# A change to a kernel

A Trainium2 kernel in Tile for eight cores. Each change is traced through the code before it is run; then its result is given, and at the end why.

## The inputs

The reference program's inputs, by name, type and shape, before any split over the cores:

~~~text
x: bfloat16 [64, 256, 256]
adj: bfloat16 [64, 256, 256]
L0_gnn_w_se: bfloat16 [3, 256]
L0_gnn_b_se: bfloat16 [3]
L0_gnn_conv1_w: bfloat16 [256, 256, 1]
L0_gnn_bn1_g: bfloat16 [256]
L0_gnn_bn1_b: bfloat16 [256]
L0_gnn_bn1_m: bfloat16 [256]
L0_gnn_bn1_v: bfloat16 [256]
L0_gnn_conv2_w: bfloat16 [256, 256, 17]
L0_gnn_bn2_g: bfloat16 [256]
L0_gnn_bn2_b: bfloat16 [256]
L0_gnn_bn2_m: bfloat16 [256]
L0_gnn_bn2_v: bfloat16 [256]
L0_gnn_w_msg: bfloat16 [256, 256]
L0_gnn_b_msg: bfloat16 [256]
L0_gnn_w_ih: bfloat16 [768, 512]
L0_gnn_b_ih: bfloat16 [768]
L0_gnn_w_hh: bfloat16 [768, 256]
L0_gnn_b_hh: bfloat16 [768]
L1_gnn_W_rel: bfloat16 [256, 256]
L1_gnn_b_rel: bfloat16 [256]
L1_gnn_W_root: bfloat16 [256, 256]
L1_gnn_ln_gamma: bfloat16 [256]
L1_gnn_ln_beta: bfloat16 [256]
~~~

## The kernel

This version passes the check below.

~~~python
from concourse import mybir, bass
from concourse.libnrt import PhysicalAddress, get_dma_mask_from_physical, logical_to_physical_core_id
from concourse.masks import make_identity
FP = mybir.dt.float32
BF = mybir.dt.bfloat16
I32 = mybir.dt.int32
ACT = mybir.ActivationFunctionType
OP = mybir.AluOpType
NB = 8
G = 4
EPS = 1e-5
def input_shard_spec():
    ax = ("core_a", "core_b", "hbm")
    return {"x": (ax, None, None), "adj": (ax, None, None)}
def kernel(tc, ins, outs):
    nc = tc.nc
    out = outs[0]
    groups = [list(range(8))]
    from contextlib import ExitStack
    es = ExitStack()
    with es:
        cst = es.enter_context(tc.sbuf_pool(name="cst", bufs=1))
        wk = es.enter_context(tc.sbuf_pool(name="wk", bufs=2))
        ps = es.enter_context(tc.psum_pool(name="ps", bufs=4))
        tmp_es = ExitStack()
        tmp = tmp_es.enter_context(tc.sbuf_pool(name="tmp", bufs=1))
        def mmt(shape, dt=FP):
            return ps.tile(shape, dt, name="mm", tag="mm", bufs=8)
        def cvt(shape):
            return mmt(shape)
        ident = cst.tile([128, 128], BF, name="ident")
        make_identity(nc, ident[:])
        xn = cst.tile([128, NB, 2, 256], BF, name="xn")
        an = tmp.tile([128, NB, 2, 256], BF, name="an")
        def load_nodes(eng, dst, src, b0, b1):
            eng.dma_start(out=dst[:, b0:b1].rearrange("q b t d -> q b (t d)"),
                          in_=src[b0:b1].rearrange("b (q t) d -> q b (t d)", t=2))
        def load_rows(eng, w, nt, cols, name):
            t = tmp.tile([128, nt, cols], BF, name=name)
            eng.dma_start(out=t[:], in_=w.rearrange("(t p) c -> p t c", p=128))
            return t
        prow = [cst.tile([16, 128], BF, name=f"prow{i}") for i in range(2)]
        pre = ["L0_gnn_"] * 10 + ["L1_gnn_"] * 2
        names = ["bn1_g", "bn1_b", "bn1_m", "bn1_v", "bn2_g", "bn2_b", "bn2_m", "bn2_v",
                 "b_ih", "b_hh", "ln_gamma", "ln_beta"]
        def load_params(eng, which, i):
            r = 0
            for n in which:
                src = ins[pre[n] + names[n]]
                k = src.shape[0] // 128
                eng.dma_start(out=prow[i][r:r + k, :], in_=src.rearrange("(k p) -> k p", p=128))
                r += k
        c2n = tmp.tile([128, 2, 256 * 17], BF, name="c2n")
        sen = cst.tile([3, 256], BF, name="sen")
        bse = cst.tile([128, 3], BF, name="bse")
        bmsg = cst.tile([128, 256], BF, name="bmsg")
        brel = cst.tile([128, 256], BF, name="brel")
        nc.vector.memset(bmsg[:], 0.0)
        nc.vector.memset(brel[:], 0.0)
        E = mybir.EngineType
        with tc.manual_schedule(engines={E.SP, E.Activation}):
            load_nodes(nc.sync, xn, ins["x"], 0, 2)
            load_params(nc.scalar, range(8), 0)
            c1n = load_rows(nc.sync, ins["L0_gnn_conv1_w"].rearrange("o i k -> o (i k)"), 2, 256, "c1n")
            load_nodes(nc.sync, xn, ins["x"], 2, 4)
            msn = load_rows(nc.sync, ins["L0_gnn_w_msg"], 2, 256, "msn")
            load_nodes(nc.sync, an, ins["adj"], 0, 4)
            c2src = ins["L0_gnn_conv2_w"].rearrange("(t p) i k -> t p (i k)", p=128)
            nc.sync.dma_start(out=c2n[:, 0, :], in_=c2src[0])
            nc.sync.dma_start(out=c2n[:, 1, :], in_=c2src[1])
            nc.gpsimd.dma_start(out=sen[:], in_=ins["L0_gnn_w_se"][:, :])
            nc.gpsimd.dma_start(out=bmsg[0:1, :], in_=ins["L0_gnn_b_msg"].rearrange("(o d) -> o d", o=1))
            nc.gpsimd.dma_start(out=bse[:], in_=ins["L0_gnn_b_se"][:].partition_broadcast(128))
            load_nodes(nc.sync, xn, ins["x"], 4, 8)
            load_nodes(nc.sync, an, ins["adj"], 4, 8)
            ihn = load_rows(nc.sync, ins["L0_gnn_w_ih"], 6, 512, "ihn")
            hhn = load_rows(nc.sync, ins["L0_gnn_w_hh"], 6, 256, "hhn")
            reln = load_rows(nc.sync, ins["L1_gnn_W_rel"], 2, 256, "reln")
            rootn = load_rows(nc.sync, ins["L1_gnn_W_root"], 2, 256, "rootn")
            load_params(nc.gpsimd, range(8, 12), 1)
            nc.gpsimd.dma_start(out=brel[0:1, :], in_=ins["L1_gnn_b_rel"].rearrange("(o d) -> o d", o=1))
        one_row = cst.tile([128, 128], BF, name="one_row")
        nc.vector.memset(one_row[:], 0.0)
        nc.vector.memset(one_row[0:1, :], 1.0)
        nident = cst.tile([128, 128], BF, name="nident")
        nc.vector.tensor_scalar_mul(nident[:], ident[:], -1.0)
        ones_c = cst.tile([128, 1], BF, name="ones_c")
        nc.vector.memset(ones_c[:], 1.0)
        def rsqrt(out_, v, n):
            t = wk.tile([128, n], FP, name="nt", tag=f"nt{n}", bufs=2)
            nc.vector.tensor_scalar(out_.bitcast(I32), v.bitcast(I32), -0.5, 1597463007.0, OP.mult, OP.add)
            for _ in range(3):
                nc.vector.tensor_mul(t[:], out_, out_)
                nc.vector.scalar_tensor_tensor(t[:], t[:], -0.5, v, OP.mult, OP.mult)
                nc.vector.scalar_tensor_tensor(out_, t[:], 1.5, out_, OP.add, OP.mult)
        pc = cst.tile([128, 32], FP, name="pc")
        bns = cst.tile([128, 8], FP, name="bns")
        gb = cst.tile([128, 8], FP, name="gb")
        def params_bn():
            pp = mmt([128, 16], BF)
            nc.tensor.transpose(pp[:], prow[0][:], ident[0:16, 0:16])
            nc.vector.tensor_copy(pc[:, 0:16], pp[:])
            tmp4 = cst.tile([128, 4], FP, name="tmp4")
            for k in range(2):
                nc.vector.tensor_scalar_add(tmp4[:, 2 * k:2 * k + 2], pc[:, 8 * k + 6:8 * k + 8], EPS)
            rs4 = cst.tile([128, 4], FP, name="rs4")
            rsqrt(rs4[:], tmp4[:], 4)
            for k in range(2):
                nc.vector.tensor_mul(bns[:, 2 * k:2 * k + 2], rs4[:, 2 * k:2 * k + 2], pc[:, 8 * k:8 * k + 2])
                nc.vector.tensor_mul(tmp4[:, 2 * k:2 * k + 2], bns[:, 2 * k:2 * k + 2], pc[:, 8 * k + 4:8 * k + 6])
                nc.vector.tensor_sub(bns[:, 4 + 2 * k:6 + 2 * k], pc[:, 8 * k + 2:8 * k + 4], tmp4[:, 2 * k:2 * k + 2])
        def params_rest():
            pp = mmt([128, 16], BF)
            nc.tensor.transpose(pp[:], prow[1][:], ident[0:16, 0:16])
            nc.vector.tensor_copy(pc[:, 16:32], pp[:])
            nc.vector.tensor_add(gb[:, 0:4], pc[:, 16:20], pc[:, 22:26])
            nc.vector.tensor_scalar_mul(gb[:, 0:4], gb[:, 0:4], 0.5)
            nc.vector.tensor_scalar_mul(gb[:, 4:6], pc[:, 26:28], 0.5)
            nc.vector.tensor_copy(gb[:, 6:8], pc[:, 20:22])
        evac_n = [0]
        def evac(dst, src, eng=None):
            evac_n[0] += 1
            if eng is nc.vector or (eng is None and evac_n[0] % 2):
                nc.vector.tensor_copy(dst, src)
            else:
                nc.scalar.copy(dst, src)
        xT = cst.tile([128, 2, NB, 256], BF, name="xT")
        aT = cst.tile([128, 2, NB, 256], BF, name="aT")
        def transpose_nodes(dst, src, b, strided):
            p = mmt([128, 2, 2, 2, 128], BF)
            for bb in range(2):
                for t in range(2):
                    for k in range(2):
                        if strided:
                            s = src[:, b + bb, t, k:256:2]
                        else:
                            s = src[:, b + bb, t, k * 128:(k + 1) * 128]
                        nc.tensor.transpose(p[:, k, bb, t, :], s, ident[:])
            evac(dst[:, :, b:b + 2, :], p[:].rearrange("p k b t n -> p k b (t n)"), nc.vector)
        def transpose_w(dst, src, nt, nk):
            per = max(1, 8 // nt)
            for k0 in range(0, nk, per):
                kn = min(per, nk - k0)
                p = mmt([128, per, nt, 128], BF)
                for k in range(kn):
                    for t in range(nt):
                        nc.tensor.transpose(p[:, k, t, :], src[:, t, (k0 + k) * 128:(k0 + k + 1) * 128], ident[:])
                evac(dst[:, k0:k0 + kn, :], p[:, 0:kn].rearrange("p k t n -> p k (t n)"))
                yield
        c1T = cst.tile([128, 2, 256], BF, name="c1T")
        msT = cst.tile([128, 2, 256], BF, name="msT")
        seT = cst.tile([128, 2, 3], BF, name="seT")
        flt = wk.tile([128, 37, 2, 256], BF, name="flt", tag="flt", bufs=1)
        w2 = flt[:, 0:17]
        f12, f21, f23, f32_, f22 = [flt[:, 17 + 4 * j:21 + 4 * j] for j in range(5)]
        w16 = w2[:, 16]
        def taps(k):
            return w2[:, k:k + 13:4]
        def direct(k, n):
            return [w2[:, k + 4 * j] for j in range(n)]
        def comb(f, five):
            return [f[:, j] for j in range(4)] + ([w16] if five else [])
        filt = {(1, 1): direct(0, 5), (1, 2): comb(f12, True), (1, 3): direct(2, 4),
                (2, 1): comb(f21, True), (2, 2): comb(f22, True), (2, 3): comb(f23, False),
                (3, 1): direct(1, 4), (3, 2): comb(f32_, False), (3, 3): direct(3, 4)}
        def prep_conv2():
            c2v = c2n[:].rearrange("p t (i k) -> p t i k", k=17)
            for ot in range(2):
                nc.vector.tensor_scalar(c2n[:, ot, :], c2n[:, ot, :], bns[:, 2 + ot:3 + ot], None, OP.mult)
                for k0 in (0, 2, 1, 3, 16):
                    nk = 4 if k0 < 4 else 1
                    p = mmt([128, 4, 2, 128], BF)
                    for j in range(nk):
                        for it in range(2):
                            nc.tensor.transpose(p[:, j, it, :], c2v[:, ot, it * 128:(it + 1) * 128, k0 + 4 * j], ident[:])
                    evac((taps(k0) if nk == 4 else w2[:, 16:17])[:, :, :, ot * 128:(ot + 1) * 128], p[:, 0:nk])
                    if ot == 1 and k0 == 2:
                        nc.vector.tensor_add(f12[:], taps(0), taps(2))
                    yield
            nc.gpsimd.tensor_add(f32_[:], taps(1), taps(3))
            nc.vector.tensor_add(f21[:], taps(0), taps(1))
            nc.vector.tensor_add(f23[:], taps(2), taps(3))
            nc.vector.tensor_add(f22[:], f21[:], f23[:])
        ihT = cst.tile([128, 4, 768], BF, name="ihT")
        hhT = cst.tile([128, 2, 768], BF, name="hhT")
        relw = cst.tile([128, 2, 256], BF, name="relw")
        rootw = cst.tile([128, 2, 256], BF, name="rootw")
        crow = cst.tile([128, 4, 256], BF, name="crow")
        def prep_rest():
            params_rest()
            yield
            yield from transpose_w(hhT, hhn, 6, 2)
            yield from transpose_w(ihT, ihn, 6, 4)
            for k in range(2):
                nc.vector.tensor_scalar(relw[:, k, :], reln[:, k, :], pc[:, 28 + k:29 + k], None, OP.mult)
                nc.vector.tensor_scalar(rootw[:, k, :], rootn[:, k, :], pc[:, 28 + k:29 + k], None, OP.mult)
            bsel = tmp.tile([128, 2, 2, 128], BF, name="bsel")
            nc.gpsimd.memset(bsel[:], 0.0)
            osel = tmp.tile([128, 128], BF, name="osel")
            nc.gpsimd.memset(osel[:], 0.0)
            nc.gpsimd.memset(crow[:], 0.0)
            for q in range(4):
                for k in range(2):
                    nc.gpsimd.tensor_copy(bsel[:, 0, k, 32 * q + 13:32 * q + 14], pc[:, 30 + k:31 + k])
                    nc.gpsimd.tensor_copy(bsel[:, 1, k, 32 * q + 14:32 * q + 15], pc[:, 30 + k:31 + k])
                nc.gpsimd.memset(osel[0:1, 32 * q + 14:32 * q + 15], 1.0)
            yield
            pcr = mmt([128, 256])
            for k in range(2):
                nc.tensor.matmul(pcr[:], bsel[:, 0, k, :], reln[:, k, :], start=(k == 0), stop=False)
                nc.tensor.matmul(pcr[:], bsel[:, 1, k, :], rootn[:, k, :], start=False, stop=False)
            nc.tensor.matmul(pcr[:], osel[:], brel[:], start=False, stop=True)
            for q in range(4):
                nc.vector.tensor_copy(crow[32 * q:32 * q + 32, q, :], pcr[32 * q:32 * q + 32, :])
            yield
        xcv = cst.tile([128, 2, NB, 256], BF, name="xcv")
        xnm = cst.tile([128, 2, NB, 256], BF, name="xnm")
        hp = [cst.tile([128, 2, G, 4, 68], BF, name=f"hp{g}") for g in range(NB // G)]
        lrTs = {}
        sqs = {}
        def conv1(g, first=False):
            b0 = g * G
            h = hp[g]
            nc.gpsimd.memset(h[:, :, :, :, 0:2], 0.0)
            nc.gpsimd.memset(h[:, :, :, :, 66:68], 0.0)
            for b in range(b0, b0 + G, 2):
                transpose_nodes(xT, xn, b, False)
                yield
            if first:
                yield from transpose_w(c1T, c1n, 2, 2)
                params_bn()
                yield from transpose_w(msT, msn, 2, 2)
                psp = mmt([128, 2, 4], BF)
                for k in range(2):
                    nc.tensor.transpose(psp[:, k, 0:3], sen[:, k * 128:(k + 1) * 128], ident[0:3, 0:3])
                nc.vector.tensor_copy(seT[:], psp[:, :, 0:3])
                yield
            for b in range(b0, b0 + G, 2):
                for ot in range(2):
                    p = mmt([128, 512])
                    for k in range(2):
                        nc.tensor.matmul(p[:], c1T[:, k, ot * 128:(ot + 1) * 128], xT[:, k, b:b + 2, :],
                                         start=(k == 0), stop=(k == 1))
                    nc.scalar.activation(h[:, ot, b - b0:b - b0 + 2, :, 2:66].rearrange("p b (t e) m -> p (b t) e m", e=2),
                                         p[:].rearrange("p (x m e) -> p x e m", e=2, m=64), ACT.Relu,
                                         bias=bns[:, 4 + ot:5 + ot], scale=bns[:, ot:ot + 1])
                yield
        def seqs(g, u):
            h = hp[g]
            sq = sqs.setdefault(g, {})
            P = [h[:, :, :, c, :].rearrange("p i b m -> p (i b) m") for c in (0, 2, 1, 3)]
            ve, po = nc.vector, nc.gpsimd
            def seq(name, a, bb, la, lb, n, eng, tag=None):
                s = wk.tile([128, 2, G, 68], BF, name="s" + name, tag="s" + (tag or name), bufs=1)
                v = s[:].rearrange("p i b m -> p (i b) m")
                eng.tensor_sub(v[:, :, 0:n], a[:, :, la:la + n], bb[:, :, lb:lb + n])
                sq[name] = s
                return v
            if u == 1:
                d = seq("d01", P[0], P[1], 0, 0, 68, ve, "d")
                v2 = seq("12", P[2], P[3], 0, 0, 68, ve)
                seq("11", d, v2, 0, 0, 68, ve)
                seq("13", d, v2, 1, 0, 67, po)
            elif u == 3:
                d = seq("d12", P[1], P[2], 0, 0, 68, po, "d")
                v2 = seq("32", P[3], P[0], 0, 1, 67, ve)
                seq("31", d, v2, 0, 0, 67, ve)
                seq("33", d, v2, 1, 0, 67, po)
            else:
                sq["22"] = h[:, :, :, 3, :]
                seq("21", P[1], P[3], 0, 0, 68, po)
                seq("23", P[1], P[3], 1, 0, 67, po)
        def message(g):
            b0 = g * G
            ve, po = nc.vector, nc.gpsimd
            lr = wk.tile([128, 2, 2, G, 32], BF, name="lr", tag="lr", bufs=2)
            nc.gpsimd.memset(lr[:], 0.0)
            sp = mmt([128, 2, G, 4])
            for t in range(2):
                for b in range(G):
                    for k in range(2):
                        nc.tensor.matmul(sp[:, t, b, 0:3], xT[:, k, b0 + b, t * 128:(t + 1) * 128], seT[:, k, :],
                                         start=(k == 0), stop=(k == 1))
            s32 = wk.tile([128, 2 * G, 4], FP, name="sml", tag="sml", bufs=2)
            spv = sp[:].rearrange("p t b c -> p (t b) c")
            nc.vector.tensor_tensor(s32[:, :, 0:3], spv[:, :, 0:3],
                                    bse[:].unsqueeze(1).to_broadcast([128, 2 * G, 3]), OP.add)
            yield
            L = lr[:, 0].rearrange("p t b c -> p (t b) c")
            R = lr[:, 1].rearrange("p t b c -> p (t b) c")
            po.tensor_copy(R[:, :, 0:3], s32[:, :, 0:3])
            po.tensor_copy(R[:, :, 6:9], s32[:, :, 0:3])
            po.tensor_sub(R[:, :, 3:6], s32[:, :, 0:3], R[:, :, 0:3])
            po.tensor_scalar_mul(L[:, :, 0:3], R[:, :, 0:3], -2.0)
            po.tensor_scalar_mul(L[:, :, 3:6], R[:, :, 0:3], -2.0)
            po.tensor_scalar_mul(L[:, :, 6:9], R[:, :, 3:6], -2.0)
            ss = wk.tile([128, 2 * G, 4], FP, name="ss", tag="ss", bufs=2)
            ve.tensor_mul(ss[:, :, 0:3], s32[:, :, 0:3], s32[:, :, 0:3])
            ve.tensor_reduce(ss[:, :, 3:4], ss[:, :, 0:3], mybir.AxisListType.X, OP.add)
            ve.tensor_copy(L[:, :, 9:10], ss[:, :, 3:4])
            ve.tensor_sub(L[:, :, 10:11], ss[:, :, 3:4], L[:, :, 9:10])
            ve.tensor_copy(R[:, :, 11:13], L[:, :, 9:11])
            po.memset(L[:, :, 11:13], 1.0)
            po.memset(L[:, :, 14:15], 1.0)
            po.memset(R[:, :, 9:11], 1.0)
            for b in range(b0, b0 + G, 2):
                transpose_nodes(aT, an, b, True)
                yield
            sp2 = mmt([128, 2, G, 1])
            for t in range(2):
                for b in range(G):
                    for k in range(2):
                        nc.tensor.matmul(sp2[:, t, b, :], aT[:, k, b0 + b, t * 128:(t + 1) * 128], ones_c[:],
                                         start=(k == 0), stop=(k == 1))
            nc.vector.tensor_copy(L[:, :, 13:14], sp2[:].rearrange("p t b c -> p (t b) c"))
            def msgs(b):
                msg = wk.tile([128, 2, 256], BF, name="msg", tag="msg", bufs=2)
                p = mmt([128, 2, 256])
                for t in range(2):
                    for k in range(2):
                        nc.tensor.matmul(p[:, t, :], xT[:, k, b0 + b, t * 128:(t + 1) * 128], msT[:, k, :],
                                         start=(k == 0), stop=False)
                    nc.tensor.matmul(p[:, t, :], one_row[:], bmsg[:], start=False, stop=True)
                nc.scalar.activation(msg[:], p[:], ACT.Relu)
                return msg
            def nmp(b, msg, am):
                p = mmt([128, 2, 256])
                for dt in range(2):
                    for t in range(2):
                        nc.tensor.matmul(p[:, dt, :], msg[:, t, dt * 128:(dt + 1) * 128], am[:, t, :],
                                         start=(t == 0), stop=(t == 1))
                nc.scalar.copy(xnm[:, :, b0 + b, :], p[:])
            nxt = msgs(0)
            yield
            lrp = mmt([128, 2, 2, 128], BF)
            for s in range(2):
                for t in range(2):
                    nc.tensor.transpose(lrp[:, s, t, :], lr[:, s, t].rearrange("p b c -> p (b c)"), ident[:])
            lrT = wk.tile([128, 2, 256], BF, name="lrT", tag="lrT", bufs=2)
            nc.vector.tensor_copy(lrT[:], lrp[:].rearrange("p s t n -> p s (t n)"))
            lrTs[g] = lrT
            prev = None
            for b in range(G):
                msg = nxt
                yield
                p = mmt([128, 2, 256])
                for t in range(2):
                    nc.tensor.matmul(p[:, t, :], lrT[32 * b:32 * b + 13, 0, t * 128:(t + 1) * 128],
                                     lrT[32 * b:32 * b + 13, 1, :], start=True, stop=True,
                                     tile_position=(32 * b, 0))
                am = wk.tile([128, 2, 256], BF, name="am", tag="am", bufs=2)
                nc.scalar.activation(am[:], p[:], ACT.Exp, scale=-1.0)
                nc.vector.tensor_mul(am[:], am[:], aT[:, :, b0 + b, :])
                if b + 1 < G:
                    yield
                    if prev is not None:
                        nmp(*prev)
                        prev = None
                    nxt = msgs(b + 1)
                    prev = (b, msg, am)
                else:
                    yield
                    if prev is not None:
                        nmp(*prev)
                    yield
                    nmp(b, msg, am)
            yield
        def conv2(g, after=None):
            b0 = g * G
            sq = sqs[g]
            M = {}
            for u in (1, 3, 2):
                for ot in range(2):
                    cx, cy = cvt([128, 2, G, 64]), cvt([128, G, 64])
                    for v, dst in ((1, cx[:, 0]), (3, cx[:, 1]), (2, cy[:])):
                        f = filt[(u, v)]
                        s = sq[f"{u}{v}"]
                        inj = {(1, 1): (ident, 0, 0), (1, 3): (ident, 0, 1),
                               (3, 1): (nident, 1, 0), (3, 3): (nident, 1, 1)}.get((u, v))
                        n = 2 * len(f) + (inj is not None)
                        if inj is not None:
                            w_, t_, e_ = inj
                            nc.tensor.matmul(dst, w_[:], xT[:, ot, b0:b0 + G, t_ * 128 + e_:t_ * 128 + 128:2],
                                             start=True, stop=False)
                        i = int(inj is not None)
                        for it in range(2):
                            for j, wt in enumerate(f):
                                nc.tensor.matmul(dst, wt[:, it, ot * 128:(ot + 1) * 128], s[:, it, :, j:j + 64],
                                                 start=(i == 0), stop=(i == n - 1))
                                i += 1
                        if v != 2:
                            yield
                    tq = wk.tile([128, G * 64], FP, name="tq", tag="tq", bufs=2)
                    if u == 2:
                        nc.scalar.activation(tq[:], cy[:].rearrange("p b m -> p (b m)"), ACT.Identity,
                                             bias=bns[:, 6 + ot:7 + ot])
                    else:
                        nc.scalar.copy(tq[:], cy[:].rearrange("p b m -> p (b m)"))
                    m = wk.tile([128, 2, G * 64], BF, name=f"m{u}", tag=f"m{u}", bufs=2 if u != 2 else 1)
                    nc.vector.tensor_tensor(m[:], cx[:].rearrange("p e b m -> p e (b m)"),
                                            tq[:].unsqueeze(1).to_broadcast([128, 2, G * 64]), OP.add)
                    M[u, ot] = m
                    if u == 2:
                        for par, uu, op in ((0, 1, OP.add), (1, 3, OP.subtract)):
                            y = M[uu, ot]
                            nc.vector.tensor_tensor(y[:].rearrange("p e x -> p (e x)"),
                                                    m[:].rearrange("p e x -> p (e x)"),
                                                    y[:].rearrange("p e x -> p (e x)"), op)
                            nc.scalar.activation(
                                xcv[:, ot, b0:b0 + G, par * 128:par * 128 + 128].rearrange("p b (m e) -> p e b m", e=2),
                                y[:].rearrange("p e (b m) -> p e b m", b=G), ACT.Relu)
                    yield
                if after is not None:
                    after(u)
        held = {}
        def stage_f(b):
            srcs_i = [xcv[:, 0, b:b + 2, :], xcv[:, 1, b:b + 2, :], xnm[:, 0, b:b + 2, :], xnm[:, 1, b:b + 2, :]]
            srcs_h = [xT[:, 0, b:b + 2, :], xT[:, 1, b:b + 2, :]]
            q = wk.tile([128, 2, 512], BF, name="q", tag="q", bufs=2)
            def gate(col, ih, hh, extra=None):
                p = mmt([128, 512])
                lst = []
                if hh:
                    lst += [(hhT[:, k, col:col + 128], srcs_h[k]) for k in range(2)]
                if ih:
                    lst += [(ihT[:, k, col:col + 128], srcs_i[k]) for k in (2, 3, 0, 1)]
                if extra is not None:
                    lst.append((ident[:], extra))
                for i, (w, s) in enumerate(lst):
                    nc.tensor.matmul(p[:], w, s, start=(i == 0), stop=(i == len(lst) - 1))
                return p
            def wt(name):
                return wk.tile([128, 512], BF, name=name, tag=name, bufs=2)
            for dt in range(2):
                c0 = dt * 128
                pr = gate(c0, True, True)
                tr = wt("tr")
                nc.scalar.activation(tr[:], pr[:], ACT.Tanh, bias=gb[:, dt:dt + 1], scale=0.5)
                yield
                phn = gate(512 + c0, False, True)
                ghn = wt("ghn")
                nc.scalar.activation(ghn[:], phn[:], ACT.Identity, bias=gb[:, 4 + dt:5 + dt], scale=0.5)
                rg = wt("rg")
                nc.vector.scalar_tensor_tensor(rg[:], tr[:], 1.0, ghn[:], OP.add, OP.mult)
                pz = gate(256 + c0, True, True)
                tz = wt("tz")
                nc.scalar.activation(tz[:], pz[:], ACT.Tanh, bias=gb[:, 2 + dt:3 + dt], scale=0.5)
                yield
                pn = gate(512 + c0, True, False, rg[:])
                nn = wt("nn")
                nc.scalar.activation(nn[:], pn[:], ACT.Tanh, bias=gb[:, 6 + dt:7 + dt])
                dd = wt("dd")
                xf = xT[:, dt, b:b + 2, :].rearrange("p b n -> p (b n)")
                nc.vector.tensor_sub(dd[:], xf, nn[:])
                nc.vector.scalar_tensor_tensor(q[:, dt, :], tz[:], -1.0, dd[:], OP.add, OP.mult)
                yield
            st = wk.tile([128, 4, 6], FP, name="st", tag="st", bufs=2)
            mv = wk.tile([128, 4, 2], FP, name="mv", tag="mv", bufs=2)
            va = wk.tile([128, 2, 4], FP, name="va", tag="va", bufs=2)
            rsd = wk.tile([128, 2, 4], FP, name="rsd", tag="rsd", bufs=2)
            nmr = wk.tile([128, 4], FP, name="nmr", tag="nmr", bufs=2)
            y = wk.tile([128, 2, 2, 256], BF, name="y", tag="y", bufs=2)
            x1n = wk.tile([128, 2, 2, 256], BF, name="x1n", tag="x1n", bufs=2)
            hn = wk.tile([128, 2, 2, 256], BF, name="hn", tag="hn", bufs=2)
            p = mmt([128, 2, 2, 2, 128], BF)
            for bb in range(2):
                for t in range(2):
                    for dt in range(2):
                        o = bb * 256 + t * 128
                        nc.tensor.transpose(p[:, bb, t, dt, :], q[:, dt, o:o + 128], ident[:])
            for bb in range(2):
                nc.vector.scalar_tensor_tensor(y[:, bb].rearrange("p t d -> p (t d)"),
                                               xn[:, b + bb].rearrange("p t d -> p (t d)"), 4.0,
                                               p[:, bb].rearrange("p t d n -> p (t d n)"), OP.mult, OP.add)
                for t in range(2):
                    i = bb * 2 + t
                    nc.vector.bn_stats(st[:, i, :], y[:, bb, t, :])
                    nc.vector.bn_aggr(mv[:, i, :], st[:, i, :])
            nc.vector.tensor_scalar(va[:, 0, :], mv[:, :, 1], 0.25, EPS, OP.mult, OP.add)
            nc.vector.tensor_scalar(va[:, 1, :], mv[:, :, 1], 1.0 + EPS, 4 * EPS * EPS, OP.mult, OP.add)
            rsqrt(rsd[:].rearrange("p a b -> p (a b)"), va[:].rearrange("p a b -> p (a b)"), 8)
            nc.vector.scalar_tensor_tensor(nmr[:], mv[:, :, 0], -1.0, rsd[:, 0, :], OP.mult, OP.mult)
            for bb in range(2):
                for t in range(2):
                    i = bb * 2 + t
                    nc.vector.tensor_scalar(hn[:, bb, t, :], y[:, bb, t, :],
                                            mv[:, i, 0:1], rsd[:, 1, i:i + 1], OP.subtract, OP.mult)
                    nc.scalar.activation(x1n[:, bb, t, :], y[:, bb, t, :], ACT.Identity,
                                         bias=nmr[:, i:i + 1], scale=rsd[:, 0, i:i + 1])
            yield
            held[b] = (x1n, hn)
        def stage_k(b, last=False):
            lrT, bl = lrTs[b // G], b % G
            x1n, hn = held.pop(b)
            mine = wk.tile([128, 2, 512], BF, name="mine", tag="mine", bufs=2)
            hT = wk.tile([128, 2, 2, 256], BF, name="hT", tag="hT", bufs=2)
            ag = [None, None]
            w = x1n
            st2 = wk.tile([128, 4, 6], FP, name="st2", tag="st2", bufs=2)
            mv2 = wk.tile([128, 4, 2], FP, name="mv2", tag="mv2", bufs=2)
            rs2 = wk.tile([128, 4], FP, name="rs2", tag="rs2", bufs=2)
            va2 = wk.tile([128, 4], FP, name="va2", tag="va2", bufs=2)
            p = mmt([128, 2, 2, 2, 128], BF)
            for bb in range(2):
                for t in range(2):
                    for k in range(2):
                        nc.tensor.transpose(p[:, k, bb, t, :], hn[:, bb, t, k * 128:(k + 1) * 128], ident[:])
            evac(hT[:], p[:].rearrange("p k b t n -> p k b (t n)"), nc.vector)
            for bb in range(2):
                pa = mmt([128, 2, 256])
                for dt in range(2):
                    for t in range(2):
                        nc.tensor.matmul(pa[:, dt, :], hn[:, bb, t, dt * 128:(dt + 1) * 128], aT[:, t, b + bb, :],
                                         start=(t == 0), stop=(t == 1))
                ag[bb] = wk.tile([128, 2, 256], BF, name="ag", tag="ag", bufs=2)
                nc.scalar.copy(ag[bb][:], pa[:])
            yield
            def finish(lo, n):
                nc.vector.tensor_scalar_add(va2[:, lo:lo + n], mv2[:, lo:lo + n, 1], EPS)
                rsqrt(rs2[:, lo:lo + n], va2[:, lo:lo + n], n)
                for i in range(lo, lo + n):
                    bb, t = i // 2, i % 2
                    nc.vector.tensor_scalar(mine[:, bb, t * 256:(t + 1) * 256], w[:, bb, t, :],
                                            mv2[:, i, 0:1], rs2[:, i:i + 1], OP.subtract, OP.mult)
            for bb in range(2):
                pcv = mmt([128, 2, 256])
                for t in range(2):
                    for k in range(2):
                        nc.tensor.matmul(pcv[:, t, :], hT[:, k, bb, t * 128:(t + 1) * 128], rootw[:, k, :],
                                         start=(k == 0), stop=False)
                    nc.tensor.matmul(pcv[:, t, :], lrT[:, 0, t * 128:(t + 1) * 128], crow[:, bl + bb, :],
                                     start=False, stop=False)
                    for k in range(2):
                        nc.tensor.matmul(pcv[:, t, :], ag[bb][:, k, t * 128:(t + 1) * 128], relw[:, k, :],
                                         start=False, stop=(k == 1))
                nc.vector.scalar_tensor_tensor(w[:, bb], pcv[:], 0.0, x1n[:, bb], OP.max, OP.add)
                for t in range(2):
                    i = bb * 2 + t
                    nc.vector.bn_stats(st2[:, i, :], w[:, bb, t, :])
                    nc.vector.bn_aggr(mv2[:, i, :], st2[:, i, :])
                if last:
                    finish(2 * bb, 2)
                    send(b + bb, 1, mine[:, bb:bb + 1, :])
                    yield
            if not last:
                finish(0, 4)
                send(b, 2, mine[:])
            yield
        x_es = [None]
        slots = {}
        def open_exchange(recv, sends):
            if x_es[0] is not None:
                x_es[0].close()
            x_es[0] = ExitStack()
            aps, o = [], 0
            for b, n in sends:
                aps.append(recv[:, o * 4096:(o + n) * 4096].rearrange("p (r b f) -> p r b f", r=8, b=n))
                o += n
            cc = x_es[0].enter_context(tc.collective(replica_groups=groups, shared_outs=aps, sems=len(sends),
                                                 alternate_barrier_sems=True))
            for (b, n), ap, sem in zip(sends, aps, cc.sems):
                slots[b] = (cc, ap, sem)
        def send(b, n, src):
            cc, ap, sem = slots[b]
            ov = out.rearrange("(r b) (q t) d -> b q r (t d)", b=NB, t=2)
            for arm in tc.SwitchCoreId([E.Pool, E.SP], n=128):
                rank = arm.logical % 8
                home = arm.logical - rank
                to = logical_to_physical_core_id(home)
                if rank:
                    cc.remote_dma(ap[:, rank], src, remote_sem=sem, pid=PhysicalAddress.from_phys(to).pnc,
                                  routing_id=arm.pa.rid, dma_engine_mask=get_dma_mask_from_physical(int(arm), to))
                else:
                    for bb in range(n):
                        nc.sync.dma_start(out=ov[b + bb][:, 0, :], in_=src[:, bb, :])
                    cc.wait_entry_barrier(synchronizes=[ap])
                    total = sum(bin(get_dma_mask_from_physical(logical_to_physical_core_id(home + r), to)).count("1")
                                for r in range(1, 8))
                    cc.wait_inc(sem, total, acquire=[ap])
                    for bb in range(n):
                        nc.sync.dma_start(out=ov[b + bb][:, 1:8, :], in_=ap[:, 1:8, bb, :])
        def step(g_, n=1):
            for _ in range(n):
                try:
                    next(g_)
                except StopIteration:
                    return False
            return True
        def weave(*gs):
            gs = list(gs)
            while gs:
                gs = [g_ for g_ in gs if step(g_)]
        def chain(*gs):
            for g_ in gs:
                yield from g_
        def pause(n):
            for _ in range(n):
                yield
        def all_seqs(g):
            for u in (1, 3, 2):
                seqs(g, u)
            yield
        with tc.manual_schedule(engines={mybir.EngineType.PE}):
            weave(chain(conv1(0, True), all_seqs(0)))
            weave(message(0), prep_conv2())
            weave(conv2(0, lambda u: seqs(1, u)), chain(conv1(1), prep_rest(), message(1)))
            tmp_es.close()
            late = es.enter_context(tc.sbuf_pool(name="late", bufs=1, reuse_waits="tile"))
            recv_a = late.tile([128, 4 * 4096], BF, name="recv_a")
            open_exchange(recv_a, ((0, 2), (2, 2)))
            weave(conv2(1), chain(stage_f(0), pause(5), stage_k(0), stage_f(2)))
            weave(chain(stage_f(4), stage_k(2)))
            recv_b = wk.tile([128, 4 * 4096], BF, name="recv_b", tag="flt", bufs=1)
            open_exchange(recv_b, ((4, 2), (6, 1), (7, 1)))
            weave(chain(stage_f(6), stage_k(4), stage_k(6, True)))
            x_es[0].close()
~~~

## The check

Each version is built for the chip and then run in the instruction-level simulator with its race detector on. The run must end, and the outputs must be finite and agree with the reference within bounds. A version can fail by a data race, a semaphore race, a deadlock, NaN or inf, wrong values, a read of memory that it has not written, or a refusal by the build. The simulator fills memory that was never written with NaN and refuses most reads of bytes that still belong to an earlier tile. Tile gives a tile its slot at its first write; tiles of one tag take their slots in the order in which the code first writes them, while other ready work may be reordered; a deadlock over slots is found when the kernel is built.

## Change 1, to the kernel above

~~~diff
--- before.py
+++ after.py
@@ -39,7 +39,7 @@
             t = tmp.tile([128, nt, cols], BF, name=name)
             eng.dma_start(out=t[:], in_=w.rearrange("(t p) c -> p t c", p=128))
             return t
-        prow = [cst.tile([16, 128], BF, name=f"prow{i}") for i in range(2)]
+        prow = [cst.tile([16, 128], BF, name=f"prow{i}") for i in range(3)]
         pre = ["L0_gnn_"] * 10 + ["L1_gnn_"] * 2
         names = ["bn1_g", "bn1_b", "bn1_m", "bn1_v", "bn2_g", "bn2_b", "bn2_m", "bn2_v",
                  "b_ih", "b_hh", "ln_gamma", "ln_beta"]
@@ -60,7 +60,8 @@
         E = mybir.EngineType
         with tc.manual_schedule(engines={E.SP, E.Activation}):
             load_nodes(nc.sync, xn, ins["x"], 0, 2)
-            load_params(nc.scalar, range(8), 0)
+            load_params(nc.scalar, range(4), 0)
+            load_params(nc.gpsimd, range(4, 8), 2)
             c1n = load_rows(nc.sync, ins["L0_gnn_conv1_w"].rearrange("o i k -> o (i k)"), 2, 256, "c1n")
             load_nodes(nc.sync, xn, ins["x"], 2, 4)
             msn = load_rows(nc.sync, ins["L0_gnn_w_msg"], 2, 256, "msn")
@@ -82,33 +83,31 @@
         one_row = cst.tile([128, 128], BF, name="one_row")
         nc.vector.memset(one_row[:], 0.0)
         nc.vector.memset(one_row[0:1, :], 1.0)
-        nident = cst.tile([128, 128], BF, name="nident")
-        nc.vector.tensor_scalar_mul(nident[:], ident[:], -1.0)
         ones_c = cst.tile([128, 1], BF, name="ones_c")
         nc.vector.memset(ones_c[:], 1.0)
         def rsqrt(out_, v, n):
             t = wk.tile([128, n], FP, name="nt", tag=f"nt{n}", bufs=2)
-            nc.vector.tensor_scalar(out_.bitcast(I32), v.bitcast(I32), -0.5, 1597463007.0, OP.mult, OP.add)
-            for _ in range(3):
+            c = 0.703952253
+            nc.vector.tensor_scalar(out_.bitcast(I32), v.bitcast(I32), -0.5, 1595932665.0, OP.mult, OP.add)
+            for k0, k1 in ((-1.0, 2.38924456), (-0.5 * c ** 3, 1.5 * c)):
                 nc.vector.tensor_mul(t[:], out_, out_)
-                nc.vector.scalar_tensor_tensor(t[:], t[:], -0.5, v, OP.mult, OP.mult)
-                nc.vector.scalar_tensor_tensor(out_, t[:], 1.5, out_, OP.add, OP.mult)
+                nc.vector.scalar_tensor_tensor(t[:], t[:], k0, v, OP.mult, OP.mult)
+                nc.vector.scalar_tensor_tensor(out_, t[:], k1, out_, OP.add, OP.mult)
         pc = cst.tile([128, 32], FP, name="pc")
         bns = cst.tile([128, 8], FP, name="bns")
         gb = cst.tile([128, 8], FP, name="gb")
-        def params_bn():
-            pp = mmt([128, 16], BF)
-            nc.tensor.transpose(pp[:], prow[0][:], ident[0:16, 0:16])
-            nc.vector.tensor_copy(pc[:, 0:16], pp[:])
-            tmp4 = cst.tile([128, 4], FP, name="tmp4")
-            for k in range(2):
-                nc.vector.tensor_scalar_add(tmp4[:, 2 * k:2 * k + 2], pc[:, 8 * k + 6:8 * k + 8], EPS)
-            rs4 = cst.tile([128, 4], FP, name="rs4")
-            rsqrt(rs4[:], tmp4[:], 4)
-            for k in range(2):
-                nc.vector.tensor_mul(bns[:, 2 * k:2 * k + 2], rs4[:, 2 * k:2 * k + 2], pc[:, 8 * k:8 * k + 2])
-                nc.vector.tensor_mul(tmp4[:, 2 * k:2 * k + 2], bns[:, 2 * k:2 * k + 2], pc[:, 8 * k + 4:8 * k + 6])
-                nc.vector.tensor_sub(bns[:, 4 + 2 * k:6 + 2 * k], pc[:, 8 * k + 2:8 * k + 4], tmp4[:, 2 * k:2 * k + 2])
+        def params_bn(k):
+            pp = mmt([128, 8], BF)
+            nc.tensor.transpose(pp[:], prow[2 * k][0:8, :], ident[0:8, 0:8])
+            c = pc[:, 8 * k:8 * k + 8]
+            nc.vector.tensor_copy(c, pp[:])
+            v = cst.tile([128, 2], FP, name=f"bnv{k}")
+            nc.vector.tensor_scalar_add(v[:], c[:, 6:8], EPS)
+            rs = cst.tile([128, 2], FP, name=f"bnr{k}")
+            rsqrt(rs[:], v[:], 2)
+            nc.vector.tensor_mul(bns[:, 2 * k:2 * k + 2], rs[:], c[:, 0:2])
+            nc.vector.tensor_mul(v[:], bns[:, 2 * k:2 * k + 2], c[:, 4:6])
+            nc.vector.tensor_sub(bns[:, 4 + 2 * k:6 + 2 * k], c[:, 2:4], v[:])
         def params_rest():
             pp = mmt([128, 16], BF)
             nc.tensor.transpose(pp[:], prow[1][:], ident[0:16, 0:16])
@@ -166,7 +165,6 @@
         def prep_conv2():
             c2v = c2n[:].rearrange("p t (i k) -> p t i k", k=17)
             for ot in range(2):
-                nc.vector.tensor_scalar(c2n[:, ot, :], c2n[:, ot, :], bns[:, 2 + ot:3 + ot], None, OP.mult)
                 for k0 in (0, 2, 1, 3, 16):
                     nk = 4 if k0 < 4 else 1
                     p = mmt([128, 4, 2, 128], BF)
@@ -187,6 +185,7 @@
         rootw = cst.tile([128, 2, 256], BF, name="rootw")
         crow = cst.tile([128, 4, 256], BF, name="crow")
         def prep_rest():
+            params_bn(1)
             params_rest()
             yield
             yield from transpose_w(hhT, hhn, 6, 2)
@@ -228,7 +227,7 @@
                 yield
             if first:
                 yield from transpose_w(c1T, c1n, 2, 2)
-                params_bn()
+                params_bn(0)
                 yield from transpose_w(msT, msn, 2, 2)
                 psp = mmt([128, 2, 4], BF)
                 for k in range(2):
@@ -262,7 +261,7 @@
                 seq("11", d, v2, 0, 0, 68, ve)
                 seq("13", d, v2, 1, 0, 67, po)
             elif u == 3:
-                d = seq("d12", P[1], P[2], 0, 0, 68, po, "d")
+                d = seq("d12", P[1], P[2], 0, 0, 68, ve, "d")
                 v2 = seq("32", P[3], P[0], 0, 1, 67, ve)
                 seq("31", d, v2, 0, 0, 67, ve)
                 seq("33", d, v2, 1, 0, 67, po)
@@ -365,7 +364,7 @@
                     yield
                     nmp(b, msg, am)
             yield
-        def conv2(g, after=None):
+        def conv2(g, after=None, last=False):
             b0 = g * G
             sq = sqs[g]
             M = {}
@@ -375,14 +374,7 @@
                     for v, dst in ((1, cx[:, 0]), (3, cx[:, 1]), (2, cy[:])):
                         f = filt[(u, v)]
                         s = sq[f"{u}{v}"]
-                        inj = {(1, 1): (ident, 0, 0), (1, 3): (ident, 0, 1),
-                               (3, 1): (nident, 1, 0), (3, 3): (nident, 1, 1)}.get((u, v))
-                        n = 2 * len(f) + (inj is not None)
-                        if inj is not None:
-                            w_, t_, e_ = inj
-                            nc.tensor.matmul(dst, w_[:], xT[:, ot, b0:b0 + G, t_ * 128 + e_:t_ * 128 + 128:2],
-                                             start=True, stop=False)
-                        i = int(inj is not None)
+                        n, i = 2 * len(f), 0
                         for it in range(2):
                             for j, wt in enumerate(f):
                                 nc.tensor.matmul(dst, wt[:, it, ot * 128:(ot + 1) * 128], s[:, it, :, j:j + 64],
@@ -391,14 +383,11 @@
                         if v != 2:
                             yield
                     tq = wk.tile([128, G * 64], FP, name="tq", tag="tq", bufs=2)
-                    if u == 2:
-                        nc.scalar.activation(tq[:], cy[:].rearrange("p b m -> p (b m)"), ACT.Identity,
-                                             bias=bns[:, 6 + ot:7 + ot])
-                    else:
-                        nc.scalar.copy(tq[:], cy[:].rearrange("p b m -> p (b m)"))
+                    nc.scalar.activation(tq[:], cy[:].rearrange("p b m -> p (b m)"), ACT.Identity,
+                                         bias=bns[:, 6 + ot:7 + ot] if u == 2 else 0.0, scale=bns[:, 2 + ot:3 + ot])
                     m = wk.tile([128, 2, G * 64], BF, name=f"m{u}", tag=f"m{u}", bufs=2 if u != 2 else 1)
-                    nc.vector.tensor_tensor(m[:], cx[:].rearrange("p e b m -> p e (b m)"),
-                                            tq[:].unsqueeze(1).to_broadcast([128, 2, G * 64]), OP.add)
+                    nc.vector.scalar_tensor_tensor(m[:], cx[:].rearrange("p e b m -> p e (b m)"), bns[:, 2 + ot:3 + ot],
+                                                   tq[:].unsqueeze(1).to_broadcast([128, 2, G * 64]), OP.mult, OP.add)
                     M[u, ot] = m
                     if u == 2:
                         for par, uu, op in ((0, 1, OP.add), (1, 3, OP.subtract)):
@@ -406,14 +395,18 @@
                             nc.vector.tensor_tensor(y[:].rearrange("p e x -> p (e x)"),
                                                     m[:].rearrange("p e x -> p (e x)"),
                                                     y[:].rearrange("p e x -> p (e x)"), op)
+                            yv = y[:].rearrange("p e (b m) -> p e b m", b=G)
+                            (nc.vector if last else nc.gpsimd).tensor_add(
+                                yv, yv, xT[:, ot, b0:b0 + G, par * 128:par * 128 + 128].rearrange(
+                                    "p b (m e) -> p e b m", e=2))
                             nc.scalar.activation(
                                 xcv[:, ot, b0:b0 + G, par * 128:par * 128 + 128].rearrange("p b (m e) -> p e b m", e=2),
-                                y[:].rearrange("p e (b m) -> p e b m", b=G), ACT.Relu)
+                                yv, ACT.Relu)
                     yield
                 if after is not None:
                     after(u)
         held = {}
-        def stage_f(b):
+        def stage_f(b, split=False):
             srcs_i = [xcv[:, 0, b:b + 2, :], xcv[:, 1, b:b + 2, :], xnm[:, 0, b:b + 2, :], xnm[:, 1, b:b + 2, :]]
             srcs_h = [xT[:, 0, b:b + 2, :], xT[:, 1, b:b + 2, :]]
             q = wk.tile([128, 2, 512], BF, name="q", tag="q", bufs=2)
@@ -433,15 +426,15 @@
                 return wk.tile([128, 512], BF, name=name, tag=name, bufs=2)
             for dt in range(2):
                 c0 = dt * 128
+                phn = gate(512 + c0, False, True)
+                ghn = wt("ghn")
+                nc.scalar.activation(ghn[:], phn[:], ACT.Identity, bias=gb[:, 4 + dt:5 + dt], scale=0.5)
                 pr = gate(c0, True, True)
                 tr = wt("tr")
                 nc.scalar.activation(tr[:], pr[:], ACT.Tanh, bias=gb[:, dt:dt + 1], scale=0.5)
-                yield
-                phn = gate(512 + c0, False, True)
-                ghn = wt("ghn")
-                nc.scalar.activation(ghn[:], phn[:], ACT.Identity, bias=gb[:, 4 + dt:5 + dt], scale=0.5)
                 rg = wt("rg")
                 nc.vector.scalar_tensor_tensor(rg[:], tr[:], 1.0, ghn[:], OP.add, OP.mult)
+                yield
                 pz = gate(256 + c0, True, True)
                 tz = wt("tz")
                 nc.scalar.activation(tz[:], pz[:], ACT.Tanh, bias=gb[:, 2 + dt:3 + dt], scale=0.5)
@@ -456,8 +449,6 @@
                 yield
             st = wk.tile([128, 4, 6], FP, name="st", tag="st", bufs=2)
             mv = wk.tile([128, 4, 2], FP, name="mv", tag="mv", bufs=2)
-            va = wk.tile([128, 2, 4], FP, name="va", tag="va", bufs=2)
-            rsd = wk.tile([128, 2, 4], FP, name="rsd", tag="rsd", bufs=2)
             nmr = wk.tile([128, 4], FP, name="nmr", tag="nmr", bufs=2)
             y = wk.tile([128, 2, 2, 256], BF, name="y", tag="y", bufs=2)
             x1n = wk.tile([128, 2, 2, 256], BF, name="x1n", tag="x1n", bufs=2)
@@ -476,17 +467,21 @@
                     i = bb * 2 + t
                     nc.vector.bn_stats(st[:, i, :], y[:, bb, t, :])
                     nc.vector.bn_aggr(mv[:, i, :], st[:, i, :])
-            nc.vector.tensor_scalar(va[:, 0, :], mv[:, :, 1], 0.25, EPS, OP.mult, OP.add)
-            nc.vector.tensor_scalar(va[:, 1, :], mv[:, :, 1], 1.0 + EPS, 4 * EPS * EPS, OP.mult, OP.add)
-            rsqrt(rsd[:].rearrange("p a b -> p (a b)"), va[:].rearrange("p a b -> p (a b)"), 8)
-            nc.vector.scalar_tensor_tensor(nmr[:], mv[:, :, 0], -1.0, rsd[:, 0, :], OP.mult, OP.mult)
-            for bb in range(2):
-                for t in range(2):
-                    i = bb * 2 + t
-                    nc.vector.tensor_scalar(hn[:, bb, t, :], y[:, bb, t, :],
-                                            mv[:, i, 0:1], rsd[:, 1, i:i + 1], OP.subtract, OP.mult)
-                    nc.scalar.activation(x1n[:, bb, t, :], y[:, bb, t, :], ACT.Identity,
-                                         bias=nmr[:, i:i + 1], scale=rsd[:, 0, i:i + 1])
+                if not split and bb == 0:
+                    continue
+                lo, hi = (2 * bb, 2 * bb + 2) if split else (0, 4)
+                va = wk.tile([128, 2, hi - lo], FP, name="va", tag=f"va{hi - lo}", bufs=2)
+                rsd = wk.tile([128, 2, hi - lo], FP, name="rsd", tag=f"rsd{hi - lo}", bufs=2)
+                nc.vector.tensor_scalar(va[:, 0, :], mv[:, lo:hi, 1], 0.25, EPS, OP.mult, OP.add)
+                nc.vector.tensor_scalar(va[:, 1, :], mv[:, lo:hi, 1], 1.0 + EPS, 4 * EPS * EPS, OP.mult, OP.add)
+                rsqrt(rsd[:].rearrange("p a b -> p (a b)"), va[:].rearrange("p a b -> p (a b)"), 2 * (hi - lo))
+                for i in range(lo, hi):
+                    nc.vector.tensor_scalar(hn[:, i // 2, i % 2, :], y[:, i // 2, i % 2, :],
+                                            mv[:, i, 0:1], rsd[:, 1, i - lo:i - lo + 1], OP.subtract, OP.mult)
+                nc.vector.scalar_tensor_tensor(nmr[:, lo:hi], mv[:, lo:hi, 0], -1.0, rsd[:, 0, :], OP.mult, OP.mult)
+                for i in range(lo, hi):
+                    nc.scalar.activation(x1n[:, i // 2, i % 2, :], y[:, i // 2, i % 2, :], ACT.Identity,
+                                         bias=nmr[:, i:i + 1], scale=rsd[:, 0, i - lo:i - lo + 1])
             yield
             held[b] = (x1n, hn)
         def stage_k(b, last=False):
@@ -500,13 +495,12 @@
             mv2 = wk.tile([128, 4, 2], FP, name="mv2", tag="mv2", bufs=2)
             rs2 = wk.tile([128, 4], FP, name="rs2", tag="rs2", bufs=2)
             va2 = wk.tile([128, 4], FP, name="va2", tag="va2", bufs=2)
-            p = mmt([128, 2, 2, 2, 128], BF)
             for bb in range(2):
-                for t in range(2):
-                    for k in range(2):
-                        nc.tensor.transpose(p[:, k, bb, t, :], hn[:, bb, t, k * 128:(k + 1) * 128], ident[:])
-            evac(hT[:], p[:].rearrange("p k b t n -> p k b (t n)"), nc.vector)
-            for bb in range(2):
+                p = mmt([128, 2, 2, 128], BF)
+                for t in range(2):
+                    for k in range(2):
+                        nc.tensor.transpose(p[:, k, t, :], hn[:, bb, t, k * 128:(k + 1) * 128], ident[:])
+                evac(hT[:, :, bb, :], p[:].rearrange("p k t n -> p k (t n)"), nc.vector)
                 pa = mmt([128, 2, 256])
                 for dt in range(2):
                     for t in range(2):
@@ -514,7 +508,7 @@
                                          start=(t == 0), stop=(t == 1))
                 ag[bb] = wk.tile([128, 2, 256], BF, name="ag", tag="ag", bufs=2)
                 nc.scalar.copy(ag[bb][:], pa[:])
-            yield
+                yield
             def finish(lo, n):
                 nc.vector.tensor_scalar_add(va2[:, lo:lo + n], mv2[:, lo:lo + n, 1], EPS)
                 rsqrt(rs2[:, lo:lo + n], va2[:, lo:lo + n], n)
@@ -541,10 +535,13 @@
                 if last:
                     finish(2 * bb, 2)
                     send(b + bb, 1, mine[:, bb:bb + 1, :])
+                    if bb == 0:
+                        yield
+                elif bb == 0:
                     yield
-            if not last:
-                finish(0, 4)
-                send(b, 2, mine[:])
+                else:
+                    finish(0, 4)
+                    send(b, 2, mine[:])
             yield
         x_es = [None]
         slots = {}
@@ -593,6 +590,14 @@
         def chain(*gs):
             for g_ in gs:
                 yield from g_
+        def take(g_, n):
+            for _ in range(n):
+                if not step(g_):
+                    return
+                yield
+        def play(*parts):
+            for g_, n in parts:
+                step(g_, n)
         def pause(n):
             for _ in range(n):
                 yield
@@ -601,16 +606,25 @@
                 seqs(g, u)
             yield
         with tc.manual_schedule(engines={mybir.EngineType.PE}):
-            weave(chain(conv1(0, True), all_seqs(0)))
-            weave(message(0), prep_conv2())
-            weave(conv2(0, lambda u: seqs(1, u)), chain(conv1(1), prep_rest(), message(1)))
+            weave(conv1(0, True))
+            m0 = message(0)
+            step(m0, 4)
+            seqs(0, 1)
+            prep = prep_conv2()
+            weave(prep, chain(pause(2), take(m0, 4)))
+            seqs(0, 3)
+            seqs(0, 2)
+            weave(conv2(0, lambda u: seqs(1, u)), chain(m0, conv1(1), prep_rest(), message(1)))
             tmp_es.close()
             late = es.enter_context(tc.sbuf_pool(name="late", bufs=1, reuse_waits="tile"))
             recv_a = late.tile([128, 4 * 4096], BF, name="recv_a")
             open_exchange(recv_a, ((0, 2), (2, 2)))
-            weave(conv2(1), chain(stage_f(0), pause(5), stage_k(0), stage_f(2)))
-            weave(chain(stage_f(4), stage_k(2)))
+            f = {b: stage_f(b, b == 6) for b in range(0, NB, 2)}
+            k = {b: stage_k(b, b == 6) for b in range(0, NB, 2)}
+            c = conv2(1, last=True)
+            weave(c, chain(f[0], pause(4), k[0], take(f[2], 4)))
+            play((f[2], 2), (f[4], 1), (f[2], 2), (f[4], 5), (k[2], 2), (f[4], 2), (k[2], 3))
             recv_b = wk.tile([128, 4 * 4096], BF, name="recv_b", tag="flt", bufs=1)
             open_exchange(recv_b, ((4, 2), (6, 1), (7, 1)))
-            weave(chain(stage_f(6), stage_k(4), stage_k(6, True)))
+            play((f[6], 6), (k[4], 2), (f[6], 2), (k[4], 3), (k[6], 5))
             x_es[0].close()
~~~

### Trace

**Step 1. The hunks in order.**
- `prow` grows to three [16,128] tiles. bn1 parameters go to `prow[0]`, bn2 parameters to `prow[2]` from the gpsimd queue.
- `nident` goes. `rsqrt` gets two iterations with new constants.
- `params_bn` becomes `params_bn(k)`: k=0 writes `bns` columns 0:2 and 4:6, k=1 writes 2:4 and 6:8.
- `prep_conv2` loses the scaling of `c2n`. `prep_rest` now begins with `params_bn(1)`, and `conv1` calls `params_bn(0)`.
- `d12` moves from Pool to Vector.
- `conv2` loses the identity injections, scales by `bns[:, 2 + ot:3 + ot]` in `tq` and `m`, and adds `xT` to `y`.
- `stage_f` reorders its gates and gets `split`. `stage_k` transposes per `bb` and has other yields.
- `take` and `play` are new, and the top-level weave is rewritten.

**Step 2. Parameter rows.** Each bn vector has 256 values, since `k = src.shape[0] // 128` is 2 for the [128,2] columns it fills. Four names fill rows 0..7, and the transpose reads `prow[2 * k][0:8, :]`, so `prow[0]` or `prow[2]`, both loaded under those names. The result [128,8] lands in `pc[:, 8k:8k+8]`: g 0:2, b 2:4, m 4:6, v 6:8. `params_bn(k)` reads exactly those. `prow[1]` stays with `range(8, 12)`. The indices agree.

**Step 3. `rsqrt`.** With c = 0.703952253, the first trip leaves y' = y(2.38924456 − v·y²), to be scaled by c. The second trip computes y'(1.5c − 0.5c³·v·y'²), which is a Newton step on c·y'. The scale is folded correctly. Two refinements from a tuned start suit BF16 outputs.

**Step 4. The residual in `conv2`.** The old injection added x times +1 into u=1 and −1 into u=3, and the output used m2+y1 and m2−y3, so both halves got +x. The new `tensor_add(yv, yv, xT[..., par * 128 ...])` adds x for both parities directly. The operands are in SBUF, so Pool is legal for it. Removing `nident` leaves no printed reader. The scale on both `cx` and `cy` replaces the scale on the weights. The arithmetic is equivalent, provided `bns[:, 2:4]` is written by then.

**Step 5. Who writes `bns[:, 2:4]` before `conv2(0)` reads it?** The only writer is `params_bn(1)`, called at the head of `prep_rest`. That generator stands in `chain(m0, conv1(1), prep_rest(), message(1))`, woven with `conv2(0)`, which `weave` steps first. The rounds need counting.

`message` yields: 1 after `s32`, 2 and 3 after the two `aT` transposes, 4 after `msgs(0)`. b=0 gives 5 and 6, b=1 gives 7 and 8, b=2 gives 9 and 10. b=3 gives 11, 12 and 13, and the closing yield is 14. `step(m0, 4)` stops at 4. In `weave(prep, chain(pause(2), take(m0, 4)))` the pause takes two rounds and `take` four, so m0 stands at yield 8. Six yields remain.

Thus chain rounds 1..6 are m0. Round 7 ends m0 and enters `conv1(1)`, whose four yields (two transposes, two conv blocks) take rounds 7..10. `prep_rest` starts in round 11.

`conv2(0)` yields for u=1, ot=0: after v=1 (round 1), after v=3 (round 2), then in round 3 the v=2 matmuls, `tq` with `scale=bns[:, 2 + ot:3 + ot]`, and `m` with the same column. Round 3 reads column 2 and round 6 reads column 3, eight and five rounds before `params_bn(1)` is issued in code.

**Step 6. Could Tile repair that order?** Tile takes read-after-write edges from the access history in code order. A read that precedes the write gets a write-after-read edge instead: `params_bn(1)` would have to wait for the read. So `bns[:, 2:4]` is read unwritten on every schedule. Columns 0:2 and 4:6 were written by `params_bn(0)`, so the tile has a slot, but columns 2:4 have never been filled. u=2 reads `bns[:, 6 + ot:7 + ot]` in rounds 15 and 18, after round 11, so those alone would be in time.

**Step 7. Who writes `hp[1]` before `seqs(1, 1)`?** `conv2(0)` yields three times per ot, so six for u=1, and `after(1)` runs at the start of its round 7. Being first in the list, it calls `seqs(1, 1)` before the chain's round 7. There `d = seq("d01", P[0], P[1], ...)` and `v2` read `hp[1]`. Its pad memsets come in chain round 7 and its ReLU writes in rounds 9 and 10. In the old weave `conv1(1)` took rounds 1..4, ahead of round 7. Now the whole tile is read before its first write, which is also the event that gives it a slot. This is a second certain read of unwritten memory, and later results of group 1 would be wrong besides. `seqs(1, 3)` comes in round 13 and is in time.

**Step 8. The remaining schedule counts.** `stage_f` has 3+3 yields plus one, and sets `held[b]` on the eighth step. f[2] gets 4+2+2 = 8, f[4] 1+5+2 = 8, f[6] 6+2 = 8. `stage_k` has four yields, five steps: k[2] 2+3, k[4] 2+3, k[6] 5. `held` is set before each first `stage_k` step: f[2] is done before k[2], f[4] before k[4], f[6] before k[6]. The group-1 `xcv` is complete before f[4], because that weave ends first.

**Step 9. Slots of shared tags.** `x1n` and `hn` have two slots. f[4] first writes its pair at step 7, when k[0] has finished with the first. f[6] does so after k[2] has finished. `d12` on Vector takes the slot of `d01` after the Pool read for "13", and Tile orders that. No cycle appears here.

**Step 10. Weighing.** Two faults of one kind are certain: `bns[:, 2:4]` read in round 3 and `hp[1]` read in round 7, each before any write. The forecast is a read of never-written memory. The nearest alternative is that NaN from `bns` is what gets reported, since the simulator fills unwritten bytes with NaN. A refusal over `hp[1]` having no slot is possible too.

Verdict before the run: it reads memory that it has not written, or goes out of bounds (chance of passing: 3 in 100).

### Result

The version read memory that it had not written, or went out of bounds.

~~~text
concourse.bass_interp.WorkerFailure: Worker process crashed during simulation: 1 (exit code 1), 2 (exit code 1), 3 (exit code 1), 4 (exit code 1), 5 (exit code 1), 6 (exit code 1), 7 (exit code 1), 8 (exit code 1)
Worker 1 raised RuntimeError: Attempt to read data for sbuf tensor hp1_183 (id: 42) accessed memory that's uninitialized
(The other workers' errors are in this exception's `raised`, and on stderr.)
~~~

## Trying a fix

Step 7 found it: `hp1_183` is `hp[1]`, read uninitialized by `seqs(1, 1)` before `conv1(1)` in the new chain. Step 5 holds too, for `bns[:, 2:4]`. A repair must put both writers earlier in code; moving calls keeps every new computation.

~~~diff
--- before.py
+++ after.py
@@ -186,5 +186,4 @@
         crow = cst.tile([128, 4, 256], BF, name="crow")
         def prep_rest():
-            params_bn(1)
             params_rest()
             yield
@@ -615,5 +614,6 @@
             seqs(0, 3)
             seqs(0, 2)
-            weave(conv2(0, lambda u: seqs(1, u)), chain(m0, conv1(1), prep_rest(), message(1)))
+            params_bn(1)
+            weave(conv2(0, lambda u: seqs(1, u)), chain(conv1(1), m0, prep_rest(), message(1)))
             tmp_es.close()
             late = es.enter_context(tc.sbuf_pool(name="late", bufs=1, reuse_waits="tile"))
~~~

`conv1(1)` now takes rounds 1 to 4, before `seqs(1, 1)` in round 7, and `params_bn(1)` precedes the whole weave. The suspended `m0` keeps its two `msg` and two `am` tiles, and `conv1(1)` uses neither tag; the PSUM tiles of `m0` are consumed between yields. No tile is added. What remains is a hidden second fault: accuracy of the two-step `rsqrt`, or the later residual add in BF16. Chance of passing: 88 in 100.

The patched version passed the check.

The pass confirms that the two moves together remove the refused read and that the residual and two-trip `rsqrt` stay within bounds; neither move was run alone, and the patched version was not run on a chip. It cures the fault. `m0` now resumes four rounds later, and `params_bn(1)` is issued before the weave with `conv2(0)` instead of inside it. By the yields, `chain(take(m0, 2), conv1(1), m0, prep_rest(), message(1))` would still finish `conv1(1)` in round 6.

## Why change 1 failed

The rule is that a read must be issued in code after the write that it needs. It comes from Tile drawing its dependencies from code order: a later write is made to wait for the read, never the reverse. Before the change, `conv1(1)` stood first in its chain, and `params_bn()` ran inside `conv1(0, True)`.

A chip would give wrong values (not run): the u=1 sequences for group 1 would be built from stale SBUF bytes.

The trace in hindsight. Step 7 decided it, by the same round 7 for `seqs(1, 1)` and for the start of `conv1(1)`. Step 6 errs in one remark: it says that the reads of `bns[:, 6 + ot:7 + ot]` alone would be in time, but the u=3, ot=1 read of column 3 in round 12 and the u=2 reads of columns 2 and 3 in rounds 15 and 18 also come after round 11. The verdict does not rest on it.

The first result settles step 10's doubt: the build did not refuse `hp[1]`, and the simulator stopped on its read. No run showed the `bns` fault of steps 5 and 6 by itself; it stays traced from the code, and the patched version lacks it.

Step 2 took the 256-value vectors from the shapes around them.

To carry over. When a change puts leftover generator steps in front of others in a woven chain, count the yields on both sides and check that the reads of the woven generators and of their callbacks are issued after the writes they need. The same check is due when a call that writes a shared tile moves into another generator, as `params_bn(1)` did.
